# A change to a kernel

A Trainium2 kernel in raw Bass. Each change is traced through the code before it is run; then its result is given, and at the end why.

## The inputs

The reference program's inputs, by name, type and shape:

~~~text
x: float32 [6250, 128]
src: int32 [100000]
dst: int32 [100000]
edge_attr_64: float32 [100000, 64]
edge_weight: float32 [100000]
L1_gnn_ln_g: float32 [128]
L1_gnn_ln_b: float32 [128]
L1_gnn_W_l: float32 [128, 128]
L1_gnn_b_l: float32 [128]
L1_gnn_W_r: float32 [128, 128]
L1_gnn_b_r: float32 [128]
L1_gnn_att: float32 [8, 16]
L1_gnn_bias: float32 [128]
L2_gnn_W1: float32 [320, 128]
L2_gnn_b1: float32 [128]
L2_gnn_W2: float32 [128, 128]
L2_gnn_b2: float32 [128]
L2_gnn_Wn: float32 [128, 128]
L2_gnn_bn: float32 [128]
L2_gnn_gamma: float32 [128]
L2_gnn_beta: float32 [128]
L3_gnn_w_self: float32 [128, 128]
L3_gnn_b_self: float32 [128]
L3_gnn_w_neigh: float32 [128, 128]
L3_gnn_b_neigh: float32 [128]
L3_gnn_w_id: float32 [128, 128]
L3_gnn_b_id: float32 [128]
L3_gnn_a_low: float32 [128, 1]
L3_gnn_ab_low: float32 [1]
L3_gnn_a_high: float32 [128, 1]
L3_gnn_ab_high: float32 [1]
L3_gnn_a_id: float32 [128, 1]
L3_gnn_ab_id: float32 [1]
~~~

## The kernel

This version passes the check below. Parts that the changes do not touch are left out, as marked.

~~~python
from contextlib import ExitStack
import concourse.bass as bass
from concourse import mybir
F32 = mybir.dt.float32
I32 = mybir.dt.int32
U32 = mybir.dt.uint32
BF16 = mybir.dt.bfloat16
ALU = mybir.AluOpType
ACT = mybir.ActivationFunctionType
AX_X = mybir.AxisListType.X
NODES, EDGES, D, REL, HEADS = 6250, 100000, 128, 64, 8
P = 128
# ... lines 13 to 21 left out
NB = -(-NODES // P)
NPAD = NB * P
BT = 7
NBAT = NB // BT
QE = TQ * P
UNDER_WAY = 42
WRING = 7
# ... lines 29 to 36 left out
XROWS = NPAD + P
BIG = 1.0e38
SLOPE = 0.15
# ... lines 40 to 46 stand in the diff
def gnn_program(nc, x, src_e, dst_t, prev_t, next_t, dst_e, last_row, weight_e, rel_t,
                ln_g, ln_b, W_l, b_l, W_r, b_r, att, bias,
                W1, b1, W2, b2, Wn, bn, gamma, beta,
                w_self, b_self, w_neigh, b_neigh, w_id, b_id,
                a_low, ab_low, a_high, ab_high, a_id, ab_id, out):
    with ExitStack() as ctx:
        def sb(name, shape, dt=F32):
            return ctx.enter_context(nc.sbuf_tensor(name, shape, dt))
        def sem(name):
            return ctx.enter_context(nc.semaphore(name))
# ... lines 57 to 59 left out
        xl_d, a_d, x3_d = (dram(n, (NPAD, D)) for n in ("xl", "a_src", "x3"))
# ... lines 61 to 64 left out
        nlr_d, rdeg_d = dram("node_local_rank", (NB, P), BF16), dram("reciprocal_degree", (NB, P))
# ... lines 66 to 80 left out
        node_xr = sb("node_xr", [P, NB], I32)
        rank0, offs = sb("rank0", [1, NT], I32), sb("offs", [1, NT], I32)
        block_rank = sb("block_rank", [1, NB], I32)
        dlast = sb("dlast", [TP, CH])
        w_lr, w_ab = sb("w_lr", [P, 2 * D]), sb("w_ab", [P, 2 * D])
        biases, bias_parts = sb("biases", [3, 5 * D]), sb("bias_parts", [P, 5 * D], BF16)
        b_lr, b_u, b_n = biases[:, 0:2 * D], biases[:, 2 * D:3 * D], biases[:, 3 * D:5 * D]
        b_lr_parts, b_u_parts, b_n_parts = (bias_parts[:, f:t] for f, t in ((0, 2 * D), (2 * D, 3 * D), (3 * D, 5 * D)))
        ones_b, lnb3 = sb("ones_b", [P, P], BF16), sb("lnb3", [P, 3])
# ... lines 90 to 92 left out
        w2_s, wn_s = sb("w2_s", [P, D]), sb("wn_s", [P, D])
        biasg_b, b2_b, gamma_b, beta_b = (sb(n, [P, D]) for n in ("biasg_b", "b2_b", "gamma_b", "beta_b"))
        w_x, w_n = sb("w_x", [P, 2 * D]), sb("w_n", [P, 2 * D])
        b_x = sb("b_x", [1, 2 * D])
        a_b, ab_b = sb("a_b", [P, 3 * D]), sb("ab_b", [P, 3])
        xa = sb("xa", [P, NB, D])
        srcq = sb("srcq", [P, RING * TQ], I32)
        g = sb("g", [P, WRING * TQ, D])
        work = sb("work", [P, 3 * WRING * QE])
        win = work[:, 0:WRING * QE].rearrange("p (r f) -> p r f", f=D)
        rel = work[:, WRING * QE:2 * WRING * QE].rearrange("p (s e) -> p s e", e=QE)
        lrb = work[:, 2 * WRING * QE:2 * WRING * QE + WRING * QE // 2].bitcast(BF16).rearrange(
            "p (s e) -> p s e", e=QE)
        pen = work[0:TQ * HEADS, 2 * WRING * QE + WRING * QE // 2:3 * WRING * QE].rearrange(
            "p (s k e) -> p s k e", k=2, e=P)
        nlr = work[:, 3 * WRING * QE - BT * P:3 * WRING * QE].bitcast(BF16).rearrange("p (s n) -> p s n", s=2)
        chain_m = work[0:TP, WRING * QE:WRING * QE + CH * (CH + 1) // 2 * TP].rearrange("p (k t) -> p k t", t=TP)
        crec = sb("crec", [P, 2, TQ, 4])
        cfirst = sb("cfirst", [P, 2, TQ])
        quads = sb("quads", [P, 8, QE])
# ... lines 113 to 118 stand in the diff
        rows = nodes_ph[:, 2 * BT * P:4 * BT * P].rearrange("p (s r f) -> p s r f", s=2, f=D)
        rows_2 = nodes_ph[:, 2 * BT * P:4 * BT * P].rearrange("p (r f) -> p r f", f=2 * D)
        hi1 = hist_b[:, 0:WRING * TQ * NB].rearrange("p (r t e) -> p r t e", t=TQ, e=NB)
        lo1 = hist_b[:, WRING * TQ * NB:WRING * TQ * (NB + P)].rearrange("p (r t e) -> p r t e", t=TQ, e=P)
# ... lines 123 to 129 left out
        acc = sb("acc", [P, ACCW])
# ... lines 131 to 137 left out
        xidx = sb("xidx", [P, BT], I32)
        nodes = sb("nodes", [P, 4 * BT, D])
        y7, x7, h7, ht7 = (nodes[:, k * BT:(k + 1) * BT, :] for k in range(4))
        nt7 = sb("nt7", [P, BT, D])
        out7 = sb("out7", [P, BT, 2 * D])
# ... lines 143 to 150 left out
        def quad_rows(l, q):
            s = q % RING
            of, s = (g, s) if s < WRING else (more[l], s - WRING)
            return of[:, s * TQ:(s + 1) * TQ, :]
        bst = sb("bst", [P, BT, 6])
        mv = sb("mv", [P, 2, BT, 2])
        var, std, rstd, nshift = (sb(n, [P, 2, BT]) for n in ("var", "std", "rstd", "nshift"))
# ... lines 158 to 182 left out
        xr0_i = sb("xr0_i", [NB, P], I32)
        bank = [ctx.enter_context(nc.psum_tensor(f"bank{i}", [P, 512], F32)) for i in range(8)]
# ... lines 185 to 189 left out
        tables_in, src_in, x_in, weights_in = (sem(n) for n in ("tables_in", "src_in", "x_in", "weights_in"))
        consts_made, zeros_made, zeroed = sem("consts_made"), sem("zeros_made"), sem("zeroed")
        prep_pe, prep_dve, rows_ready, rows_saved, rank0_in = (
# ... lines 193 to 199 stand in the diff
        src_idx_ready = sem("src_idx_ready")
        partial_done, partial_copied = sem("partial_done"), sem("partial_copied")
        partial_stored = [sem(f"partial_stored{r}") for r in range(2)]
        onehot_ready = sem("onehot_ready")
        hist_ready, hist_done, hist_pe, hist_dve = (sem(n) for n in ("hist_ready", "hist_done", "hist_pe", "hist_dve"))
        loaded = {l: [sem(f"loaded{l}_{s}") for s in range(WRING)] for l in (1, 2)}
        expanded = {l: sem(f"expanded{l}") for l in (1, 2)}
        onehot_t_ready = {l: sem(f"onehot_t_ready{l}") for l in (1, 2)}
        slope_ready, leaky_ready, alpha_done, alpha_copied, alpha_t_done, scan_done, max_t_done = (
            sem(n) for n in ("slope_ready", "leaky_ready", "alpha_done", "alpha_copied", "alpha_t_done",
                             "scan_done", "max_t_done"))
        shift_ready, ex_ready, weighted = (sem(n) for n in ("shift_ready", "ex_ready", "weighted"))
        hidden_ready, hidden_used, messages_ready = (sem(n) for n in ("hidden_ready", "hidden_used", "messages_ready"))
        tails_in, last_tails_in, heads_in, chain_pe, chain_dve, chain_act, chain_out = (
            sem(n) for n in ("tails_in", "last_tails_in", "heads_in", "chain_pe", "chain_dve", "chain_act", "chain_out"))
        node_idx_ready, node_rows = sem("node_idx_ready"), sem("node_rows")
        var_ready, std_ready = sem("var_ready"), sem("std_ready")
        norm_ready, xt_done, xt_copied, z_done, node_out = (
            sem(n) for n in ("norm_ready", "xt_done", "xt_copied", "z_done", "node_out"))
        half_done, half_split = sem("half_done"), sem("half_split")
        first_states_kept = sem("first_states_kept")
        rel_cleared = sem("rel_cleared")
        rows_stored, rank_scattered = sem("rows_stored"), sem("rank_scattered")
        state_kept, state_stored = sem("state_kept"), sem("state_stored")
        scale_ready, centred, applied, split_ready = (sem(n) for n in ("scale_ready", "centred", "applied", "split_ready"))
        mix_copied, square_ready, mix_read, exp_wanted, exp_ready = (
            sem(n) for n in ("mix_copied", "square_ready", "mix_read", "exp_wanted", "exp_ready"))
        out_ready, out_stored = sem("out_ready"), sem("out_stored")
        def uses(n, q, ring):
            return (QB // ring) * n + q // ring
        def sweep(eng, stages, span=1, beside=None):
# ... lines 231 to 242 left out
            for q in range(span * QB):
                for stage, lead in stages:
                    if q + lead < span * QB:
                        stage(NIT - span, q + lead)
                if beside is not None:
# ... lines 248 to 254 stand in the diff
        def states(b):
            if isinstance(b, int):
                return xa[:, b * BT:(b + 1) * BT, :]
            return xa[:, bass.ds(b * BT, BT), :]
        def loaded_values(engine, table, first, count, top):
            _, values = nc.values_load_multi_w_load_instructions(
# ... lines 261 to 266 stand in the diff
            return v.rearrange("(o f) -> o f", o=1)
        def bcast(v, parts):
            return v.partition_broadcast(parts)
# ... lines 270 to 272 left out
        def _(sp):
# ... lines 274 to 278 left out
            sp.dma_start(xa[:], x.rearrange("(j k) f -> k j f", k=P)).then_inc(x_in, 16)
# ... lines 280 to 293 left out
            for to, of in loads:
                sp.dma_start(to, of).then_inc(weights_in, 16)
# ... lines 296 to 303 left out
            for k, of in ((0, loc), (1, lastf)):
                for c in range(CH):
                    sp.dma_start(pen_d[c * TP * HEADS:(c + 1) * TP * HEADS, k * P:(k + 1) * P].rearrange(
                        "(p h) e -> p h e", h=HEADS), of[:, c, :].unsqueeze(1).broadcast_to([TP, HEADS, P])
# ... lines 308 to 314 left out
            sp.wait_ge(rows_saved, 16 * (2 + 2 * CH))
            sp.wait_ge(hist_dve, 3)
# ... lines 317 to 335 stand in the diff
                    sp.wait_ge(node_out, NBAT * layer + b + 2)
                    sp.dma_start(to[bass.ds(b * (BT * P), BT * P), :].rearrange("(j k) f -> k j f", k=P),
                                 out7[:, :, 0:D]).then_inc(rows_stored, 16)
            def load_windows(l, by_rank):
                def stage(n, q):
                    i, s = n * QB + q, q % WRING
                    sp.wait_ge(expanded[l], i + 1)
                    _, first = nc.values_load_multi_w_load_instructions(
                        rank0[0:1, bass.ds(i * TQ, TQ)], engines=[mybir.EngineType.SP], min_val=0, max_val=NPAD,
                        skip_runtime_bounds_check_because="a rank is below the number of nodes")
                    for t in range(TQ):
                        sp.dma_start(win[:, s * TQ + t, :], by_rank[bass.ds(first[t], P), :]).then_inc(loaded[l][s], 16)
                return stage
# ... lines 349 to 366 stand in the diff
            sp.wait_ge(out_stored, 16 + 16 * NBAT)
            sp.wait_ge(rows_stored, 16 + 32 * NBAT)
            sp.wait_ge(state_stored, 16 + 16 * NBAT)
            for r in range(2):
                sp.wait_ge(partial_stored[r], 16 + 16 * NQ // 2)
        @block.gpsimd
        def _(pool):
            pool.memset(ones[:], 1.0)
            pool.memset(ones_b[:], 1.0)
# ... lines 376 to 380 left out
            pool.iota(iota_i[:], [[1, P]], base=0, channel_multiplier=0)
            pool.iota(iota_ci[:], [[0, 1]], base=0, channel_multiplier=1)
# ... lines 383 to 410 left out
            def chain():
                early = (CH - 1) * TP
                def rows_in(buf, idx, c, of, done):
                    pool.indirect_dma_start(buf[:, c, :], None, of,
                                            bass.IndirectOffsetOnAxis(idx[:, c:c + 1].bitcast(U32), 0)).then_inc(done, 16)
# ... lines 416 to 425 left out
                for c in range(CH):
                    pool.indirect_dma_start(part_d, bass.IndirectOffsetOnAxis(head_i[:, c:c + 1].bitcast(U32), 0),
                                            heads[:, c, :], None).then_inc(chain_out, 16)
                pool.wait_ge(chain_out, 16 * CH)
            def node_rows_in(b):
                pool.wait_ge(node_idx_ready, b + 1)
                pool.sem_inc(pool_step, 1)
                for r in range(BT):
                    pool.indirect_dma_start(agg[:, r, :], None, part_d,
                                            bass.IndirectOffsetOnAxis(nidx[:, r:r + 1].bitcast(U32), 0)
                                            ).then_inc(node_rows, 16)
            def rank_rows_out(l, to, b):
# ... lines 438 to 448 stand in the diff
                        pool.wait_ge(partial_done, FILLS + 3 * NQ)
                    pool.tensor_scalar(sel[:, at % 2].rearrange("p r n -> p (r n)"), nlr[:, at % 2, :], iota_col[:, 0:1],
                                       None, ALU.is_equal).then_inc(sel_ready, 1)
                else:
                    if b == 0:
                        pool.wait_ge(partial_done, FILLS + 4 * NQ)
                    pool.wait_ge(rdr_in, 16 * (b + 1))
                    to = sel[:, at % 2].rearrange("p r n -> p (r n)")
                    pool.tensor_scalar(to, nlr[:, at % 2, :], iota_col[:, 0:1], None, ALU.is_equal)
                    pool.drain()
                    pool.tensor_tensor(to, to, rdr, ALU.mult).then_inc(sel_ready, 1)
            for l, table in enumerate((x, xl_d, a_d, x3_d)):
                if l in (1, 2):
                    pool.wait_ge(rows_stored, 16 + 16 * NBAT * l)
                if l == 1:
                    pool.wait_ge(first_states_kept, 1)
                if l == 3:
                    pool.wait_ge(state_stored, 16 + 16 * NBAT)
                gather_quads(l, table)
                if l == 0:
# ... lines 469 to 486 left out
        def _(pe):
            def mm(to, lhsT, rhs, start=True, stop=True):
                return nc.tensor.matmul(to, lhsT, rhs, start=start, stop=stop, skip_group_check=True)
            def flip(to, src, stop=True):
                k = src.shape[0]
                return nc.tensor.matmul(to, src, ident[0:k, 0:k], start=True, stop=stop, is_transpose=True,
                                        skip_group_check=True)
# ... lines 494 to 504 left out
            mm(bank[4][0:TP, CH:2 * CH], ones[0:TP, 0:TP], tsm[:, 0, :]).then_inc(prep_pe, 1)
# ... lines 506 to 553 left out
            def chain_sums():
                w, per = D + HEADS, 3
                for c2 in range(CH):
                    to = bank[c2 // per][0:TP, (c2 % per) * w:(c2 % per + 1) * w]
                    for c in range(c2 + 1):
                        last = mm(to, chain_m[:, c2 * (c2 + 1) // 2 + c, :], tails[:, c, 0:w],
                                  start=(c == 0), stop=(c == c2))
                last.then_inc(chain_pe, 1)
            def to_columns(src, w, base):
                for r in range(BT):
                    last = flip(bank[base + r // 4][:, (r % 4) * P:(r % 4 + 1) * P], src[:, r, 0:w])
                return last
            def project(done, base, w_cat, bias_row):
                for r in range(BT):
                    to = bank[base + r // 2][:, (r % 2) * 2 * D:(r % 2 + 1) * 2 * D]
                    last = mm(to, ht7[:, r, :], w_cat, stop=bias_row is None)
# ... lines 570 to 584 stand in the diff
                last.then_inc(sums_done, 1)
            def tables_on_pe(m, q):
                if not is_batch(m, NIT // 2 - 1):
                    return
                if q == STEP_WEIGHTS + 1:
                    pe.wait_ge(prep_dve, 4)
                    mm(bank[1][0:3, 0:2 * D], lnb3[:], w_lr[:]).then_inc(prep_pe, 1)
                if q == STEP_TABLES + 1:
                    pe.wait_ge(hist_dve, 1)
                    mm(bank[2][0:NB, 0:2], tri[0:NB, 0:NB], htot[:]).then_inc(hist_pe, 1)
                if q == STEP_TABLES + 3:
                    pe.wait_ge(hist_dve, 2)
                    flip(bank[2][0:1, P + 2 * NB:P + 3 * NB], htot[:, 1:2])
                    for k in range(2):
                        last = flip(bank[2][:, P + k * NB:P + (k + 1) * NB], hist[:, 5 + k, :])
                    last.then_inc(hist_pe, 1)
            pe.wait_ge(offs_ready, 1)
            sweep(pe, [(sum_ranks(0, gathered_rows, None), 0), (count, COUNT_LEAD)], 2, tables_on_pe)
# ... lines 603 to 632 stand in the diff
                pe.wait_ge(loaded[1][s], 16 * (TQ + 2) * (uses(n, q, WRING) + 1))
                pe.wait_ge(onehot_t_ready[1], i + 1)
                pe.wait_ge(leaky_ready, i + 1)
                for t in range(TQ):
                    to = bank[r][:, t * P:(t + 1) * P]
                    flip(to, quad_rows(1, q)[:, t, :], stop=False)
                    last = mm(to, win[:, s * TQ + t, :], onehot_t[:, r, t * P:(t + 1) * P], start=False)
# ... lines 640 to 647 left out
            def scores_t(n, q):
# ... lines 649 to 651 left out
                flip(bank[(3, 6)[r]][0:TQ * HEADS, 0:P], alpha_s[:, r, :]).then_inc(alpha_t_done, 1)
# ... lines 653 to 671 left out
            with pe.Fori(0, NBAT) as b:
                pe.wait_ge(norm_ready, NBAT + b + 1)
                pe.wait_ge(xt_copied, NBAT + b + 1)
                to_columns(h7, D, 0).then_inc(xt_done, 1)
                pe.wait_ge(xt_copied, NBAT + b + 2)
                pe.wait_ge(node_out, NBAT + b + 1)
                project(NBAT + b, 2, w_ab[:], None)
            def expand_mlp(n, q):
# ... lines 680 to 684 left out
                for t in range(TQ):
# ... lines 686 to 688 left out
                    last = mm(to, win[:, s * TQ + t, :], onehot_t[:, r, t * P:(t + 1) * P], start=False)
                last.then_inc(expanded[2], 1)
            def second_layer(n, q):
# ... lines 692 to 694 left out
                for t in range(TQ):
                    last = mm(bank[2 + r][:, t * D:(t + 1) * D], hid[:, r, t * P:(t + 1) * P], w2_s[:])
                last.then_inc(hidden_used, 1)
            sweep(pe, [(second_layer, 1), (expand_mlp, 2),
# ... lines 699 to 712 stand in the diff
                if q == STEP_FLIP:
                    pe.wait_ge(norm_ready, 2 * NBAT + b + 1)
                    pe.wait_ge(xt_copied, 2 * NBAT + b + 1)
                    pe.wait_ge(split_ready, b + 1)
                    to_columns(x7, D, 0).then_inc(xt_done, 1)
                for half, at in enumerate((STEP_PROJECT, STEP_PROJECT2)):
                    if q == at:
                        if half == 0:
                            pe.wait_ge(xt_copied, 2 * NBAT + b + 2)
                        else:
                            pe.wait_ge(half_split, b + 1)
                        for r in OWN_ROWS[half]:
                            to = bank[OWN_BANKS[r % 4 // 2]][:, (r % 2) * 2 * D:(r % 2 + 1) * 2 * D]
                            mm(to, ht7[:, r, :], w_x[:], stop=False)
                            last = mm(to, ones[0:1, :], b_x[:], start=False)
                        last.then_inc((half_done, z_done)[half], 1)
# ... lines 729 to 738 stand in the diff
            for b in range(NBAT):
                at = 2 * NBAT + b
                pe.wait_ge(rows_copied, at + 1)
                pe.wait_ge(sel_ready, at + 1)
                pe.wait_ge(mix_copied, b + 1)
                for r in range(BT):
                    to = bank[4 + r // 2][:, (r % 2) * 2 * D:(r % 2 + 1) * 2 * D]
                    mm(to, sel[:, at % 2, r, :], rows_2[:, r, :], stop=False)
                    mm(to, ident[:], own[:, b * BT + r:b * BT + r + 1, :].broadcast_to([P, 2, D]), start=False, stop=False)
                    last = mm(to, ones_b[:], b_n_parts, start=False)
# ... lines 749 to 752 left out
        def _(act):
# ... lines 754 to 762 left out
            act.sem_inc(sums_read, 1)
# ... lines 764 to 767 left out
            for s in range(RING):
                nc.scalar.copy(srcq[:, s * TQ:(s + 1) * TQ], srct[:, s * TQ:(s + 1) * TQ]).then_inc(src_idx_ready, 1)
# ... lines 770 to 781 left out
            def refill(used, ahead):
                def stage(n, q):
                    i, s = n * QB + q, q % RING
                    act.wait_ge(used, i + 1 + ahead)
                    nc.scalar.copy(srcq[:, s * TQ:(s + 1) * TQ],
                                   srct[:, bass.ds(i * TQ + RING * TQ, TQ)]).then_inc(src_idx_ready, 1)
                return stage
            def load_columns(l):
                def stage(n, q):
# ... lines 791 to 794 left out
                    act.dma_start(lrb[:, s, :], bcast(lrank_d[bass.ds(i * TQ, TQ), :].rearrange("t e -> (t e)"), P)
                                  ).then_inc(loaded[l][s], 16)
                    if l == 1:
                        act.dma_start(pen[:, s, :, :].rearrange("p k e -> p (k e)"),
                                      pen_d[bass.ds(i * TQ * HEADS, TQ * HEADS), :]).then_inc(loaded[l][s], 16)
                    else:
                        act.dma_start(rel[0:REL, s, :], rel_t[:, bass.ds(i * QE, QE)]).then_inc(loaded[l][s], 16)
                return stage
# ... lines 803 to 818 stand in the diff
                                   bank[base + k][:, 0:c * 2 * D].rearrange("p (r f) -> p r f", f=2 * D))
                nc.scalar.copy(xidx[:], node_xr[:, bass.ds(b * BT, BT)]).then_inc(node_out, 1)
            def copy_rows(at):
                act.wait_ge(flips_done, at + 1)
                if at >= 2:
                    act.wait_ge(sums_done, at)
                nc.scalar.copy(rows[:, at % 2, 0:4, :], bank[0][:, :].rearrange("p (r f) -> p r f", f=D))
                nc.scalar.copy(rows[:, at % 2, 4:BT, :],
                               bank[1][:, 0:3 * D].rearrange("p (r f) -> p r f", f=D)).then_inc(rows_copied, 1)
            def apply_norm(of, to, k, count, done, free=None):
                act.wait_ge(scale_ready, count + 1)
                if free is not None:
                    act.wait_ge(free[0], free[1])
                for r in range(BT):
                    last = nc.scalar.activation(to[:, r, :], of[:, r, :], ACT.Identity, bias=nshift[:, k, r:r + 1],
                                                scale=rstd[:, k, r:r + 1])
                last.then_inc(done, 1)
# ... lines 836 to 859 stand in the diff
                act.wait_ge(leaky_ready, i + 1)
                nc.scalar.mul(slope[:, r, :], bank[r][:, :], SLOPE).then_inc(slope_ready, 1)
            def copy_scores(n, q):
# ... lines 863 to 865 left out
                nc.scalar.copy(alpha_s[:, r, :], bank[2][:, 0:TQ * HEADS]).then_inc(alpha_copied, 1)
# ... lines 867 to 877 left out
            def step(b):
                root(NBAT + b + 1)
                rows_out(NBAT + b, 2, b)
                columns_out(NBAT + b + 1).then_inc(xt_copied, 1)
            root(NBAT)
            columns_out(NBAT).then_inc(xt_copied, 1)
# ... lines 884 to 896 left out
            def new_states(b):
# ... lines 898 to 900 left out
                act.dma_start(x3_d[b * BT * P:(b + 1) * BT * P, :].rearrange("(j k) f -> k j f", k=P),
                              x7[:]).then_inc(state_stored, 16)
                nc.scalar.copy(states(b), x7[:]).then_inc(state_kept, 1)
# ... lines 904 to 929 left out
            def own_columns(b, q):
                if q == STEP_COLUMNS:
                    columns_out(2 * NBAT + b).then_inc(xt_copied, 1)
# ... lines 933 to 938 left out
                if q == STEP_SPLIT2:
                    act.wait_ge(z_done, 2 * NBAT + b + 2)
# ... lines 941 to 943 left out
                    nc.scalar.activation(h7[:], y7[:], ACT.Square).then_inc(split_ready, 1)
# ... lines 945 to 948 left out
            def copy_rows_2(b):
# ... lines 950 to 955 left out
                last.then_inc(rows_copied, 1)
# ... lines 957 to 970 left out
            def results(b):
                apply_norm(y7, x7, 0, 3 * NBAT + b, out_ready, (out_stored, 16 + 16 * b))
                act.wait_ge(out_ready, b + 1)
                act.dma_start(out[b * BT * P:(b + 1) * BT * P, :].rearrange("(j k) f -> k j f", k=P),
                              x7[:]).then_inc(out_stored, 16)
            def mix_step(b):
# ... lines 977 to 979 left out
                first = is_batch(b, 0)
# ... lines 981 to 992 left out
        def _(dve):
# ... lines 994 to 1079 left out
            def accumulate(l):
                def stage(n, q):
                    i = n * QB + q
                    first = loaded_values(mybir.EngineType.DVE, rank0, i * TQ, 1, NPAD)[0]
# ... lines 1084 to 1122 left out
            def norm_stats(of, k=0):
# ... lines 1124 to 1129 left out
                v.tensor_scalar(var[:, k], mv[:, k, :, 1], EPS, None, ALU.add).then_inc(var_ready, 1)
            def norm_scale(count, k=0):
                r1 = rstd[:, k]
                dve.wait_ge(std_ready, count + 1)
# ... lines 1134 to 1153 left out
            def next_indices(b):
                v.tensor_copy(nidx[:], node_row[:, bass.ds(b * BT + BT, BT)]).then_inc(node_idx_ready, 1)
            def bc7(v2):
                return v2.unsqueeze(1).broadcast_to([P, BT, D])
            def tables(m, q):
# ... lines 1159 to 1237 left out
                if q == STEP_TABLES + 4:
                    dve.wait_ge(hist_pe, 2)
                    v.tensor_copy(node_row[:, 0:NB], bank[2][:, P:P + NB])
                    v.tensor_copy(node_row[:, NB:NB + BT], bank[2][:, P:P + BT])
                    v.tensor_copy(node_xr[:], bank[2][:, P + NB:P + 2 * NB])
                    v.tensor_copy(block_rank[:], bank[2][0:1, P + 2 * NB:P + 3 * NB])
                    dve.drain()
                    dve.sem_inc(hist_dve, 1)
                    v.tensor_copy(nidx[:], node_row[:, 0:BT]).then_inc(node_idx_ready, 1)
# ... lines 1247 to 1281 stand in the diff
                dve.drain()
                v.tensor_tensor(nwt2[:], nwt2[:], var[:], ALU.mult)
                dve.drain()
                v.scalar_tensor_tensor(out=rstd[:], in0=nwt2[:], scalar=1.5, in1=rstd[:], op0=ALU.add, op1=ALU.mult)
                dve.drain()
                v.scalar_tensor_tensor(out=nshift[:, 1], in0=mv[:, 0, :, 0], scalar=-1.0, in1=rstd[:, 1],
                                       op0=ALU.mult, op1=ALU.mult)
# ... lines 1289 to 1295 stand in the diff
            dve.wait_ge(lrow_in, 16)
            dve.wait_ge(rows_saved, 16 * (2 + 2 * CH))
# ... lines 1298 to 1389 left out
            with dve.Fori(0, NBAT) as b:
# ... lines 1391 to 1406 left out
                dve.wait_ge(xt_done, NBAT + b + 1)
# ... lines 1408 to 1410 left out
                dve.sem_inc(norm_ready, 1)
# ... lines 1412 to 1427 left out
            def updated(b):
# ... lines 1429 to 1436 left out
                last.then_inc(sums_read, 1)
                dve.drain()
                norm_stats(y7)
            def scaled(b):
                dve.wait_ge(centred, b + 1)
                dve.wait_ge(applied, b + 1)
                v.tensor_tensor(h7[:], nt7[:], bc7(gamma_b[:]), ALU.mult)
                dve.drain()
            def residual(b):
                v.tensor_tensor(h7[:], h7[:], bc7(beta_b[:]), ALU.add)
                dve.drain()
# ... lines 1448 to 1453 stand in the diff
                updated(b)
                scaled(b - 1)
# ... lines 1456 to 1501 left out
            def own_gate(b, q):
                if q == STEP_STATES:
                    dve.wait_ge(xt_done, 2 * NBAT + b + 1)
                    v.tensor_copy(x7[:], states(b)).then_inc(norm_ready, 1)
# ... lines 1506 to 1532 left out
            def gates(b):
# ... lines 1534 to 1546 left out
                dve.drain()
                if b >= 1:
                    dve.wait_ge(out_ready, b)
# ... lines 1550 to 1555 stand in the diff
                dots(b)
                norm_shift(4 * NBAT + b - 1)
                gates(b)
# ... lines 1559 to 1594 left out
~~~

## The check

Each version is built for the chip and then run in the instruction-level simulator with its race detector on. The run must end, and the outputs must be finite and agree with the reference within bounds. A version can fail by a data race, a semaphore race, a deadlock, NaN or inf, wrong values, a read of memory that it has not written, or a refusal by the build. The simulator fills memory that was never written with NaN and refuses most reads of bytes that still belong to an earlier tile.

## Change 1, to the kernel above

~~~diff
--- before.py
+++ after.py
@@ -40,7 +40,7 @@
 EPS = 1e-5
 LRANK, SLOT, WEIGHT, FIRST = range(4)
 HI, LO = range(2)
-HIST_LEAD, COUNT_LEAD = 7, 5
+HIST_LEAD, COUNT_LEAD = 10, 8
 ACCW = NPAD + QE
 NO_RANK = 255.0
 assert NT * P >= EDGES and NB % BT == 0 and NT % CH == 0 and QB % RING == 0 and ZROW < PROWS
@@ -113,6 +113,7 @@
         onehot = quads[:].rearrange("p r (t e) -> p r t e", e=P)
         onehot_t, slope, hid = quads[:, 2:4, :], quads[:, 4:6, :], quads[:, 6:8, :]
         hist_b = work[:, 0:3 * CH * P].bitcast(BF16)
+        out_2 = work[:, 0:BT * 2 * D].rearrange("p (b f) -> p b f", f=2 * D)
         wins = g[:, 0:2 * BT, :].rearrange("p (s r) f -> p s r f", r=BT)
         nodes_ph = quads[:].rearrange("p r e -> p (r e)")
         sel = nodes_ph[:, 0:2 * BT * P].rearrange("p (s r n) -> p s r n", s=2, n=P)
@@ -193,7 +194,9 @@
             sem(n) for n in ("prep_pe", "prep_dve", "rows_ready", "rows_saved", "rank0_in"))
         pool_step, offs_ready = sem("pool_step"), sem("offs_ready")
         tables_kept, lrow_in = sem("tables_kept"), sem("lrow_in")
-        block_in, rdr_in = [sem(f"block_in{s}") for s in range(2)], sem("rdr_in")
+        block_in, nlr_in = ([sem(f"{n}{s}") for s in range(2)] for n in ("block_in", "nlr_in"))
+        rdr_in, first_blocks = sem("rdr_in"), sem("first_blocks")
+        pair_done, pair_read = sem("pair_done"), sem("pair_read")
         sel_ready, flips_done, rows_copied, sums_done, sums_read = (
             sem(n) for n in ("sel_ready", "flips_done", "rows_copied", "sums_done", "sums_read"))
         gathered = [sem(f"gathered{s}") for s in range(RING)]
@@ -248,7 +251,7 @@
                     beside(turns - 1, q)
         (STEP_STATES, STEP_FLIP, STEP_COLUMNS, STEP_PROJECT, STEP_SPLIT, STEP_PROJECT2, STEP_SPLIT2, STEP_DOTS,
          STEP_ROOT, STEP_SCORE, STEP_EXP, STEP_ELU, STEP_EXP2, STEP_MIX) = range(1, 29, 2)
-        STEP_WEIGHTS, STEP_TABLES = 2, 23
+        STEP_WEIGHTS, STEP_TABLES = 2, 20
         assert NIT // 2 == NBAT and STEP_TABLES + COUNT_LEAD >= 2 * QB and STEP_TABLES + 4 < 2 * QB
         def is_batch(b, batch):
             return isinstance(b, int) and b == batch
@@ -261,6 +264,12 @@
                 table[0:1, bass.ds(first, count)], engines=[engine], min_val=0, max_val=top,
                 skip_runtime_bounds_check_because="a rank is at most the number of nodes")
             return values
+        def blocks_loaded(at):
+            return 16 * BT * sum(1 for k in range(at + 1) if k % 2 == at % 2 and k % NBAT)
+        def nlr_loaded(at):
+            return 16 * (at // 2 + 1)
+        def outs(b):
+            return (out7, out_2)[b % 2]
         def col(v):
             return v.rearrange("(p o) -> p o", o=1)
         def row(v):
@@ -317,19 +326,26 @@
             sp.dma_start(nlr_d, nlr_s[:]).then_inc(tables_kept, 16)
             sp.dma_start(rdeg_d, hist[:, 7, :]).then_inc(tables_kept, 16)
             sp.wait_ge(tables_kept, 16 * 2)
+            def load_node_ranks(at):
+                b = at % NBAT
+                if at >= 2:
+                    sp.wait_ge(sel_ready, at - 1)
+                sp.dma_start(nlr[:, at % 2, :],
+                             bcast(nlr_d[b * BT:(b + 1) * BT, :].rearrange("j n -> (j n)"), P)).then_inc(nlr_in[at % 2], 16)
             def load_blocks(at):
                 b, layer = at % NBAT, (0, 2, 3)[at // NBAT]
                 first = loaded_values(mybir.EngineType.SP, block_rank, b * BT, BT, NPAD)
-                if b == 0:
+                if b == 1:
                     sp.wait_ge(partial_copied, FILLS + (layer + 1) * NQ)
                 if at >= 2:
-                    sp.wait_ge(sel_ready, at - 1)
                     sp.wait_ge(flips_done, at - 1)
                 for r in range(BT):
                     sp.dma_start(wins[:, at % 2, r, :], acc[:, bass.ds(first[r], P)]).then_inc(block_in[at % 2], 16)
-                sp.dma_start(nlr[:, at % 2, :],
-                             bcast(nlr_d[b * BT:(b + 1) * BT, :].rearrange("j n -> (j n)"), P)).then_inc(block_in[at % 2], 16)
-            for b in range(NBAT):
+                if b >= 2:
+                    load_node_ranks(at)
+            load_node_ranks(0)
+            load_node_ranks(1)
+            for b in range(1, NBAT):
                 load_blocks(b)
             def store_node_rows(to, layer):
                 with sp.Fori(0, NBAT) as b:
@@ -349,18 +365,24 @@
             sp.wait_ge(z_done, NBAT + 1)
             sp.dma_start(lrow_i, bcast(last_row, TP)).then_inc(lrow_in, 16)
             sp.wait_ge(rank_scattered, 16 * NB)
+            sp.wait_ge(rows_stored, 16 + 16 * NBAT)
             sweep(sp, [(load_windows(1, xr_d), 0)])
             store_node_rows(a_d, 1)
             sp.wait_ge(rank_scattered, 32 * NB)
+            load_node_ranks(NBAT)
+            load_node_ranks(NBAT + 1)
             sweep(sp, [(load_windows(2, b_d), 0)])
-            for b in range(NBAT):
+            for b in range(1, NBAT):
                 load_blocks(NBAT + b)
             def load_degrees(b):
                 if b >= 1:
                     sp.wait_ge(sel_ready, 2 * NBAT + b)
                 sp.dma_start(rdr, bcast(rdeg_d[b * BT:(b + 1) * BT, :].rearrange("j n -> (j n)"), P)).then_inc(rdr_in, 16)
             load_degrees(0)
-            for b in range(NBAT):
+            load_node_ranks(2 * NBAT)
+            load_node_ranks(2 * NBAT + 1)
+            load_degrees(1)
+            for b in range(1, NBAT):
                 load_blocks(2 * NBAT + b)
                 if b + 1 < NBAT:
                     load_degrees(b + 1)
@@ -438,11 +460,15 @@
                 pool.wait_ge(node_out, NBAT * l + b + 2)
                 pool.sem_inc(pool_step, 1)
                 for r in range(BT):
-                    pool.indirect_dma_start(to, bass.IndirectOffsetOnAxis(xidx[:, r:r + 1].bitcast(U32), 0),
-                                            out7[:, r, D:2 * D], None).then_inc(rank_scattered, 16)
+                    if l == 0:
+                        rank, of = node_xr[:, b * BT + r:b * BT + r + 1], outs(b)
+                    else:
+                        rank, of = xidx[:, r:r + 1], out7
+                    pool.indirect_dma_start(to, bass.IndirectOffsetOnAxis(rank.bitcast(U32), 0),
+                                            of[:, r, D:2 * D], None).then_inc(rank_scattered, 16)
             def select(layer, b):
                 at = {2: NBAT, 3: 2 * NBAT}[layer] + b
-                pool.wait_ge(block_in[at % 2], 16 * (BT + 1) * (at // 2 + 1))
+                pool.wait_ge(nlr_in[at % 2], nlr_loaded(at))
                 pool.wait_ge(sums_done, at)
                 if layer == 2:
                     if b == 0:
@@ -570,15 +596,19 @@
                     if bias_row is not None:
                         last = mm(to, ones_b[:], bias_row, start=False)
                 last.then_inc(z_done, 1)
-            def block_windows(at):
-                pe.wait_ge(block_in[at % 2], 16 * (BT + 1) * (at // 2 + 1))
-                return [wins[:, at % 2, r, :] for r in range(BT)]
-            def select_sums(at, bias_row=None):
+            def block_window(at, r):
+                if at % NBAT == 0:
+                    if r in (0, 4):
+                        pe.wait_ge(first_blocks, 2 * (at // NBAT) + r // 4 + 1)
+                elif r == 0:
+                    pe.wait_ge(block_in[at % 2], blocks_loaded(at))
+                return wins[:, at % 2, r, :]
+            def select_sums(at, base, bias_row=None):
                 pe.wait_ge(rows_copied, at + 1)
                 pe.wait_ge(sel_ready, at + 1)
                 pe.wait_ge(sums_read, at + 1)
                 for r in range(BT):
-                    to = bank[2 + r // 4][:, (r % 4) * D:(r % 4 + 1) * D]
+                    to = bank[base + r // 4][:, (r % 4) * D:(r % 4 + 1) * D]
                     last = mm(to, sel[:, at % 2, r, :], rows[:, at % 2, r, :], stop=bias_row is None)
                     if bias_row is not None:
                         last = mm(to, ones_b[:], bias_row, start=False)
@@ -603,30 +633,44 @@
             pe.wait_ge(hist_dve, 3)
             pe.wait_ge(partial_copied, FILLS + NQ)
             def flip_windows(at):
-                first = block_windows(at)
                 if at >= 1:
                     pe.wait_ge(rows_copied, at)
-                if at >= 2:
-                    pe.wait_ge(xt_copied, at)
-                for r in range(BT):
-                    last = flip(bank[r // 4][:, (r % 4) * P:(r % 4 + 1) * P], first[r])
+                for r in range(BT):
+                    last = flip(bank[r // 4][:, (r % 4) * P:(r % 4 + 1) * P], block_window(at, r))
                 last.then_inc(flips_done, 1)
+            def project_pairs(b):
+                last_batch = b == NBAT - 1
+                for k in range(4):
+                    to = bank[6 + k % 2]
+                    if 4 * b + k >= 2:
+                        pe.wait_ge(pair_read, 4 * b + k - 1)
+                    if last_batch:
+                        f0 = D * (1 - k // 2)
+                        for r in range(4 * (k % 2), min(4 * (k % 2) + 4, BT)):
+                            at = to[:, r % 4 * D:(r % 4 + 1) * D]
+                            mm(at, ht7[:, r, :], w_lr[:, f0:f0 + D], stop=False)
+                            last = mm(at, ones_b[:], b_lr_parts[:, f0:f0 + D], start=False)
+                    else:
+                        for r in range(2 * k, min(2 * k + 2, BT)):
+                            at = to[:, r % 2 * 2 * D:(r % 2 + 1) * 2 * D]
+                            mm(at, ht7[:, r, :], w_lr[:], stop=False)
+                            last = mm(at, ones_b[:], b_lr_parts, start=False)
+                    last.then_inc(pair_done if k < 3 else z_done, 1)
             flip_windows(0)
-            select_sums(0)
+            select_sums(0, 4)
             flip_windows(1)
+            select_sums(1, 4)
+            flip_windows(2)
             for b in range(NBAT):
-                if b + 1 < NBAT:
-                    select_sums(b + 1)
                 pe.wait_ge(norm_ready, b + 1)
-                if b + 1 < NBAT:
-                    pe.wait_ge(rows_copied, b + 2)
                 pe.wait_ge(xt_copied, b + 1)
-                to_columns(h7, D, 0).then_inc(xt_done, 1)
+                to_columns(h7, D, 2).then_inc(xt_done, 1)
                 if b + 2 < NBAT:
-                    flip_windows(b + 2)
+                    select_sums(b + 2, 4)
+                if b + 3 < NBAT:
+                    flip_windows(b + 3)
                 pe.wait_ge(xt_copied, b + 2)
-                pe.wait_ge(node_out, b + 1)
-                project(b, 4, w_lr[:], b_lr_parts)
+                project_pairs(b)
             def expand_gat(n, q):
                 i, r, s = n * QB + q, q % 2, q % WRING
                 pe.wait_ge(gathered[q % RING], 16 * TQ * (NQ // RING + uses(n, q, RING) + 1))
@@ -699,14 +743,13 @@
                        (sum_ranks(2, lambda l, q, t: msg[:, q % 2, t, 0:D], messages_ready), 1)])
             pe.wait_ge(partial_copied, FILLS + 3 * NQ)
             def update_windows(at):
-                first = block_windows(at)
                 pe.wait_ge(rows_copied, at)
                 for r in range(BT):
-                    last = mm(bank[r // 4][:, (r % 4) * D:(r % 4 + 1) * D], first[r], wn_s[:])
+                    last = mm(bank[r // 4][:, (r % 4) * D:(r % 4 + 1) * D], block_window(at, r), wn_s[:])
                 last.then_inc(flips_done, 1)
             update_windows(NBAT)
             for b in range(NBAT):
-                select_sums(NBAT + b, b_u_parts)
+                select_sums(NBAT + b, 2, b_u_parts)
                 if b + 1 < NBAT:
                     update_windows(NBAT + b + 1)
             def own_projections(b, q):
@@ -729,10 +772,9 @@
             sweep(pe, [(sum_ranks(3, gathered_rows, None), 0)], 2, own_projections)
             pe.wait_ge(partial_copied, FILLS + 4 * NQ)
             def neighbour_windows(at):
-                first = block_windows(at)
                 pe.wait_ge(rows_copied, at)
                 for r in range(BT):
-                    last = mm(bank[r // 2][:, (r % 2) * 2 * D:(r % 2 + 1) * 2 * D], first[r], w_n[:])
+                    last = mm(bank[r // 2][:, (r % 2) * 2 * D:(r % 2 + 1) * 2 * D], block_window(at, r), w_n[:])
                 last.then_inc(flips_done, 1)
             pe.wait_ge(split_ready, NBAT + 1)
             neighbour_windows(2 * NBAT)
@@ -803,16 +845,15 @@
             def root(count, k=0):
                 act.wait_ge(var_ready, count + 1)
                 nc.scalar.activation(std[:, k], var[:, k], ACT.Sqrt).then_inc(std_ready, 1)
-            def columns_out(done):
+            def columns_out(done, base=0):
                 act.wait_ge(xt_done, done + 2)
                 act.wait_ge(z_done, done + 1)
-                nc.scalar.copy(ht7[:, 0:4, :], bank[0][:, :].rearrange("p (r n) -> p r n", n=P))
-                return nc.scalar.copy(ht7[:, 4:BT, :], bank[1][:, 0:3 * P].rearrange("p (r n) -> p r n", n=P))
+                nc.scalar.copy(ht7[:, 0:4, :], bank[base][:, :].rearrange("p (r n) -> p r n", n=P))
+                return nc.scalar.copy(ht7[:, 4:BT, :], bank[base + 1][:, 0:3 * P].rearrange("p (r n) -> p r n", n=P))
             def rows_out(done, base, b):
                 act.wait_ge(z_done, done + 2)
                 act.wait_ge(rows_stored, 16 + 16 * done)
-                if not is_batch(done, 0):
-                    act.wait_ge(rank_scattered, 16 * BT * done)
+                act.wait_ge(rank_scattered, 16 * BT * done)
                 for k in range(4):
                     c = 2 if k < 3 else 1
                     nc.scalar.copy(out7[:, 2 * k:2 * k + c, :],
@@ -836,24 +877,46 @@
             sweep(act, [(refill(partial_done, FILLS), 0)], 2)
             act.wait_ge(hist_dve, 3)
             act.wait_ge(zeroed, 16 * 3)
-            def store_xl(b):
-                act.wait_ge(node_out, b + 2)
-                act.dma_start(xl_d[b * BT * P:(b + 1) * BT * P, :].rearrange("(j k) f -> k j f", k=P),
-                              out7[:, :, 0:D]).then_inc(rows_stored, 16)
-            copy_rows(0)
-            copy_rows(1)
-            for b in range(NBAT):
+            def first_std(b):
                 act.wait_ge(var_ready, b + 1)
                 nc.scalar.activation(std[:], var[:], ACT.Sqrt).then_inc(std_ready, 1)
-                if b >= 1:
-                    rows_out(b - 1, 4, b - 1)
-                    store_xl(b - 1)
-                apply_norm(y7, h7, 1, b, norm_ready, (xt_done, b + 1))
-                columns_out(b).then_inc(xt_copied, 1)
-                if b + 2 < NBAT:
-                    copy_rows(b + 2)
-            rows_out(NBAT - 1, 4, NBAT - 1)
-            store_xl(NBAT - 1)
+            def first_norm(b):
+                apply_norm((y7, x7)[b % 2], h7, 1, b, norm_ready, (xt_done, b + 1))
+            def first_rows_out(b):
+                last_batch, to = b == NBAT - 1, outs(b)
+                if b >= 2:
+                    act.wait_ge(rows_stored, 16 + 16 * (b - 1))
+                    act.wait_ge(rank_scattered, 16 * BT * (b - 1))
+                for k in range(4):
+                    if k < 3:
+                        act.wait_ge(pair_done, 3 * b + k + 1)
+                    else:
+                        act.wait_ge(z_done, b + 2)
+                    if last_batch:
+                        f0, r0, w, c = D * (1 - k // 2), 4 * (k % 2), D, 4 - k % 2
+                    else:
+                        f0, r0, w, c = 0, 2 * k, 2 * D, 2 if k < 3 else 1
+                    nc.scalar.copy(to[:, r0:r0 + c, f0:f0 + w],
+                                   bank[6 + k % 2][:, 0:c * w].rearrange("p (r f) -> p r f", f=w)).then_inc(pair_read, 1)
+                    if k == (1 if last_batch else 3):
+                        act.wait_ge(pair_read, 4 * b + k + 1)
+                        act.sem_inc(node_out, 1)
+                act.wait_ge(pair_read, 4 * b + 4)
+                act.dma_start(xl_d[b * BT * P:(b + 1) * BT * P, :].rearrange("(j k) f -> k j f", k=P),
+                              to[:, :, 0:D]).then_inc(rows_stored, 16)
+            for at in range(3):
+                copy_rows(at)
+            first_std(0)
+            first_norm(0)
+            for b in range(NBAT):
+                if b + 1 < NBAT:
+                    first_std(b + 1)
+                columns_out(b, 2).then_inc(xt_copied, 1)
+                if b + 1 < NBAT:
+                    first_norm(b + 1)
+                if b + 3 < NBAT:
+                    copy_rows(b + 3)
+                first_rows_out(b)
             def slopes(n, q):
                 i, r = n * QB + q, q % 2
                 act.wait_ge(expanded[1], i + 1 + WRING)
@@ -1247,35 +1310,48 @@
             sweep(dve, [(accumulate(0), 0), (weighted_ranks, 5), (hist_one_hots, HIST_LEAD)], 2, tables)
             dve.wait_ge(x_in, 16)
             dve.wait_ge(partial_done, FILLS + NQ)
+            def first_windows(layer):
+                first = loaded_values(mybir.EngineType.DVE, block_rank, 0, BT, NPAD)
+                at = NBAT * layer
+                dve.drain()
+                for r in range(BT):
+                    last = v.tensor_copy(wins[:, at % 2, r, :], acc[:, bass.ds(first[r], P)])
+                    if r in (3, BT - 1):
+                        last.then_inc(first_blocks, 1)
             def select(at):
-                dve.wait_ge(block_in[at % 2], 16 * (BT + 1) * (at // 2 + 1))
+                dve.wait_ge(nlr_in[at % 2], nlr_loaded(at))
                 if at >= 2:
                     dve.wait_ge(sums_done, at)
                 v.tensor_scalar(sel[:, at % 2].rearrange("p r n -> p (r n)"), nlr[:, at % 2, :], iota_col[:, 0:1],
                                 None, ALU.is_equal).then_inc(sel_ready, 1)
+            first_windows(0)
             select(0)
+            select(1)
             for b in range(NBAT):
+                y = (y7, x7)[b % 2]
                 dve.wait_ge(sums_done, b + 2)
+                if b >= 2:
+                    dve.wait_ge(norm_ready, b - 1)
+                for k in range(2):
+                    c = (4, 3)[k]
+                    last = v.tensor_tensor(y[:, 4 * k:4 * k + c, :],
+                                           bank[4 + k][:, 0:c * D].rearrange("p (r f) -> p r f", f=D),
+                                           xa[:, b * BT + 4 * k:b * BT + 4 * k + c, :], ALU.add)
+                last.then_inc(sums_read, 1)
+                dve.drain()
+                for r in range(BT):
+                    v.bn_stats(bst[:, r, :], y[:, r, :])
+                dve.drain()
+                for r in range(BT):
+                    v.bn_aggr(mv[:, 0, r, :], bst[:, r, :])
+                dve.drain()
+                v.tensor_scalar(var[:, 0], mv[:, 0, :, 1], EPS, None, ALU.add)
+                v.tensor_scalar(var[:, 1], mv[:, 0, :, 1], 1.0 + EPS, EPS * EPS, ALU.mult, ALU.add).then_inc(var_ready, 1)
+                if b + 2 < NBAT:
+                    select(b + 2)
+                dve.wait_ge(std_ready, b + 1)
                 if b >= 1:
                     dve.wait_ge(norm_ready, b)
-                for k in range(2):
-                    c = (4, 3)[k]
-                    last = v.tensor_tensor(y7[:, 4 * k:4 * k + c, :],
-                                           bank[2 + k][:, 0:c * D].rearrange("p (r f) -> p r f", f=D),
-                                           xa[:, b * BT + 4 * k:b * BT + 4 * k + c, :], ALU.add)
-                last.then_inc(sums_read, 1)
-                dve.drain()
-                for r in range(BT):
-                    v.bn_stats(bst[:, r, :], y7[:, r, :])
-                dve.drain()
-                for r in range(BT):
-                    v.bn_aggr(mv[:, 0, r, :], bst[:, r, :])
-                dve.drain()
-                v.tensor_scalar(var[:, 0], mv[:, 0, :, 1], EPS, None, ALU.add)
-                v.tensor_scalar(var[:, 1], mv[:, 0, :, 1], 1.0 + EPS, EPS * EPS, ALU.mult, ALU.add).then_inc(var_ready, 1)
-                if b + 1 < NBAT:
-                    select(b + 1)
-                dve.wait_ge(std_ready, b + 1)
                 v.reciprocal(rstd[:], std[:])
                 dve.drain()
                 v.scalar_tensor_tensor(out=nwt2[:], in0=rstd[:], scalar=-0.5, in1=rstd[:], op0=ALU.mult, op1=ALU.mult)
@@ -1289,7 +1365,7 @@
                 dve.drain()
                 dve.sem_inc(scale_ready, 1)
                 for r in range(BT):
-                    v.tensor_scalar(xa[:, b * BT + r, :], y7[:, r, :], mv[:, 0, r, 0:1], rstd[:, 0, r:r + 1],
+                    v.tensor_scalar(xa[:, b * BT + r, :], y[:, r, :], mv[:, 0, r, 0:1], rstd[:, 0, r:r + 1],
                                     ALU.subtract, ALU.mult)
                 dve.drain()
             dve.sem_inc(first_states_kept, 1)
@@ -1448,6 +1524,7 @@
                 v.tensor_tensor(h7[:], h7[:], states(b), ALU.add)
                 dve.drain()
                 norm_stats(h7, 1)
+            first_windows(1)
             updated(0)
             norm_shift(2 * NBAT)
             for b in range(1, NBAT):
@@ -1550,6 +1627,7 @@
                 v.tensor_tensor(y7[:], nt7[:], states(b), ALU.add)
                 dve.drain()
                 norm_stats(y7)
+            first_windows(2)
             dots(0)
             gates(0)
             for b in range(1, NBAT):
~~~

### Trace

1. Hunks in order.
- Leads HIST/COUNT go 7,5 to 10,8. STEP_TABLES goes 23 to 20.
- `out_2` is a view of `work[:, 0:1792]`.
- New semaphores are `nlr_in[2]`, `first_blocks`, `pair_done` and `pair_read`. New helpers are `blocks_loaded`, `nlr_loaded` and `outs`.
- SP: `load_node_ranks` is split from `load_blocks`, and batch 0 of each layer is no longer loaded by DMA. A `rows_stored` wait comes before layer 1's windows.
- Pool: the scatter uses `node_xr` and `outs(b)` for l == 0. `select` waits on `nlr_in`.
- PE: `block_window`, sums in banks 4,5, columns in banks 2,3, projections in banks 6,7.
- ACT: `columns_out` gets a base, `rows_out` loses a condition, and `first_rows_out` is new.
- DVE: `first_windows` copies windows from `acc`. y alternates y7/x7. Two selects come first.

2. Leads. NB=49 and NBAT=7. The asserts and step ranges fit NIT=14, QB=14. 20+8=28 and 20+4=24<28, so the assertion holds. hi1/lo1 have 7 slots. The gap between one-hots and count was 7-5=2 and is 10-8=2. The last count (27) is at turn 19 and the tables begin at 20. The bodies of the stages are left out, but the relative order is kept.

3. Window counts. Does `blocks_loaded` match SP? at=1 gives 112. at=2 skips k=0 and gives 112. at=8 counts k=2,4,6,8 and gives 448. SP issues exactly seven DMAs for each such k. For the node ranks, at=7 is the fourth in slot 1 (1,3,5,7): 64 = 16*(3+1). at=14 is the eighth in slot 0: 128. Both agree.

4. Reuse of the windows. SP at=8 waits flips_done 7, so at=6 in slot 0 is done. at=9 waits 8, covering at=7. at=16 waits 15, covering at=14. DVE's `first_windows` writes slots 0,1,0 at 0,7,14, after its own accumulation of the layer, which needed PE's last partial sums. `first_blocks` rises twice a layer; PE waits 1 and 2, 3 and 4, 5 and 6. Closed by `2 * (at // NBAT) + r // 4 + 1`.

5. Early node ranks. nlr is `work[:, 9856:10752]` and overlaps pen (8960:10752 on 32 partitions). Loads 7 and 8 follow `rank_scattered, 32 * NB`, the end of layer 1, and pen is loaded only for l == 1. rel and lrb end at 8960. Loads 14 and 15 wait sel_ready 13 and 14, which cover the last earlier select of each slot. `load_degrees(1)` waits sel_ready 15: Pool's select(14) needs nlr load 14, rdr_in 16 and partial sums, and no later SP work. There is no cycle. Aliases in the left-out lines cannot be judged.

6. PE and DVE start of layer 0. DVE at b=0 waits sums_done 2 while the old PE's sums(1) waited sums_read 2, so a passing kernel must start sums_done at 1. Then: flip 0, sums 0 (count 2), flip 1, DVE b=0 reads banks 4,5 (sums_read 2), sums 1 (3), flip 2. copy_rows(2) needs flips_done 3 and sums_done 2: both met. ACT std(0), norm(0), std(1) need var_ready 2, and DVE b=1 supplies it from sums_done 3. sums(2) needs rows_copied 3, sel_ready 3 and sums_read 3: all met. It advances.

7. Shared small buffers. At b=2 DVE rewrites y7 after norm_ready 1, so norm(0) has read it. rstd/nshift are rewritten after `norm_ready, b`. std(b+1) follows var_ready b+2, which comes after the reciprocal of b. h7 is guarded by xt_done b+1. These close.

8. Pair banks. Group 4b+k waits pair_read 4b+k-1, so the group two before, in the same bank, has been copied. Last batch: k=0,1 produce columns D:2D for rows 0:4 and 4:7, and k=2,3 produce 0:D. ACT's c is 4,3,4,3 and w is 128; the shapes agree. node_out rises after pair_read 4b+2 there, when the D:2D half is complete. z_done rises once a batch. ht7 is rewritten after z_done. Each PSUM tile is a full bank, and banks 0,1 / 2,3 / 4,5 / 6,7 have separate roles.

9. out7 and out_2 reuse. ACT stores at the end of batch b:
`act.dma_start(xl_d[...], to[:, :, 0:D]).then_inc(rows_stored, 16)`. At b=2 it waits `rows_stored, 16 + 16 * (b - 1)` = 32, then writes out7, still the source of store 0. The baseline is 16 by `16 + 16 * NBAT`. Store 0 was issued at the end of b=0 and store 1 at the end of b=1, with no wait on store 0 between. So both may be in flight when 32 is awaited. Can store 1's increments meet it? Yes: for instance 8 from each. The Trainium skill's page on DMA says that a DMA's 16 increments come from engines finishing independently, that two DMAs in flight on one semaphore let the wait pass early, and that one semaphore per in-flight slot is needed. The same ACT queue does not give completion order there.

10. Is there another order that closes it? Old code: `rows_out(b-1)` waited `16 + 16 * done`, every store issued so far, so only one was outstanding. New code: the waits between store 0 and batch 2's write are xt_done, z_done, flips_done, sums_done, scale_ready, var_ready and pair_done, none of them raised by the store. SP's `rows_stored, 16 + 16 * NBAT` is a full total and comes later. Nothing orders it.

11. The same for the scatters. Pool raises rank_scattered by 112 a batch. ACT at b=2 waits 112 while batch 1's seven scatters (after node_out 3) may be under way beside batch 0's seven. Pool's printed `rank_rows_out` waits only node_out. Here too the wait can be met by a mixture, and out7's second half can be overwritten while it is read. Elsewhere alternating slots have two semaphores (`nlr_in`, `block_in`, `partial_stored`), but not here.

12. Remaining places. out_2 overlaps win, and SP waits all scatters and all stores before loading windows: closed. It overlaps hist_b, whose readers finished before the tables: closed. `outs(b)` and the `node_xr` slice need an int b; Pool's calling lines are left out. node_xr was written before hist_dve rose, and ACT's node_out carries that order to Pool.

13. Weighing. Values would probably come out right in simulated time, since batch 0's store is old by batch 2. The fault is in the semaphore counting: `rows_stored` and `rank_scattered` at b=2 are awaited at a partial total with two batches in flight. It holds on every schedule as a missing guarantee. The forecast is that the race detector reports a wait that different increments can meet; a data race report on out7 is the second possibility.

Verdict before the run: it fails with a semaphore race (chance of passing: 22 in 100).

### Result

The version failed with a semaphore race.

~~~text
SemaphoreRace: Activation (I-13190) waits for semaphore $204 rows_stored >= 32, which can be met by Activation (I-13137) (incremented it to 32) and also by Activation (I-13168) (incremented it to 48): on hardware the wait may pass after either.
~~~

## Trying a fix

Step 9 found this: `rows_stored >= 32` can be met by I-13137, batch 0's store (to 32), or by I-13168, batch 1's (to 48). Step 11 names the twin on `rank_scattered`. Each issuer must await its earlier batch before issuing the next.

~~~diff
--- before.py
+++ after.py
@@ -459,4 +459,6 @@
             def rank_rows_out(l, to, b):
                 pool.wait_ge(node_out, NBAT * l + b + 2)
+                if l == 0 and b >= 1:
+                    pool.wait_ge(rank_scattered, 16 * BT * b)
                 pool.sem_inc(pool_step, 1)
                 for r in range(BT):
@@ -903,4 +905,5 @@
                         act.sem_inc(node_out, 1)
                 act.wait_ge(pair_read, 4 * b + 4)
+                act.wait_ge(rows_stored, 16 + 16 * b)
                 act.dma_start(xl_d[b * BT * P:(b + 1) * BT * P, :].rearrange("(j k) f -> k j f", k=P),
                               to[:, :, 0:D]).then_inc(rows_stored, 16)
~~~

Store 1 is now issued after store 0's increments, and batch 1's scatters after the first 112, so both partial waits count only completed work. The two buffers and all totals stay. The new waits name DMAs already issued by the same engine, so no cycle arises. The main risk is a second fault in the many other aliases and counts, some of whose users are left out. Chance of passing: 77 in 100.

The patched version passed the check.

The run bears out the two new waits together, and the reported fault is gone; nothing was run on a chip. They order more than needed, giving up overlap between successive batches' stores and scatters. "must await" is too strong: one semaphore per slot would also do. "issued by the same engine" is unproven for the base of 16, whose raiser is left out. ACT's old `rows_stored` wait at b >= 2 is now redundant. The scatter wait was not tested alone.

## Why change 1 failed

An increment that a wait did not count is safe if it is ordered after the wait or after the increments counted. Store 1's increments were ordered neither after the wait for 32 nor after store 0's increments. The reason for the danger is on the DMA skill page, as step 9 says. Before the change, `16 + 16 * done` covered every store issued so far. On a chip `out7` could be overwritten while store 0 still reads it, giving wrong `xl_d` rows (not run).

The trace in hindsight. The forecast was right, and step 9 decided it. Step 10's list, "the waits between store 0 and batch 2's write are", is incomplete. It omits `pair_read`, which ACT's own copies raise, and batch 2's own `rank_scattered` wait, which Pool's scatters raise. The store raises neither, so its conclusion stands. Step 11's second fault is real by the same arithmetic, but no run shows it alone; the patched version orders those scatters too. Step 9's phrase "one semaphore per in-flight slot is needed" is one way out: the patched version keeps one semaphore and lets only one batch be in flight. Step 5 admits that aliases in left-out lines were not judged, and step 12 rests partly on Pool's unseen calls. The patched version keeps the layout of both, which settles those doubts for the simulator only.

To carry over. When a change turns one DMA staging buffer into two alternating ones, check every wait that frees a slot. If it awaits a partial total of a semaphore that the other slot's transfer also raises, that transfer must be ordered after the wait or after the increments that the wait counts. Otherwise give each slot its own semaphore, or issue the transfer only after the counted ones have raised the count in full.
